# A change to a kernel

A Trainium2 kernel in raw Bass. Each change is traced through the code before it is run; then its result is given, and at the end why.

## The inputs

From the reference program:

~~~python
kernel_name = 'mk_prb_d1_jaxref_r8_a2012c'
_drawn_inputs = setup_inputs
def setup_inputs(seed: int=0):
    np.random.seed(seed)
    _w = jnp.asarray
    def _L0_attn_setup():
        import jax, jax.numpy as jnp
        import numpy as np
        NUM_HEADS = 16
        EPS = 1e-06
        def _phi(x):
            return jax.nn.elu(x) + 1.0
        key = jax.random.key(seed)
        ks = jax.random.split(key, 5)
        B, L, D = (4, 1024, 128)
        scale = 0.02
        return {'x': jax.random.normal(ks[0], (B, L, D), dtype=jnp.float32), 'Wq': jax.random.normal(ks[1], (D, D), dtype=jnp.float32) * scale, 'Wk': jax.random.normal(ks[2], (D, D), dtype=jnp.float32) * scale, 'Wv': jax.random.normal(ks[3], (D, D), dtype=jnp.float32) * scale, 'Wo': jax.random.normal(ks[4], (D, D), dtype=jnp.float32) * scale}
    _L0_attn_in = _L0_attn_setup()
    def _L0_ffn_setup():
        import jax, jax.numpy as jnp
        import numpy as np
        B, S, D, H, O, E, K = (4, 256, 128, 256, 128, 8, 2)
        key = jax.random.key(seed)
        ks = jax.random.split(key, 8)
        x = jax.random.normal(ks[0], (B, S, D), dtype=jnp.float32)
        gate_w = jax.random.uniform(ks[1], (E, D), dtype=jnp.float32, minval=-1, maxval=1) * np.sqrt(6.0 / D)
        gate_b = jnp.zeros((E,), dtype=jnp.float32)
        w1 = jax.random.uniform(ks[2], (E, D, H), dtype=jnp.float32, minval=-1, maxval=1) * np.sqrt(6.0 / D)
        b1 = jnp.zeros((E, H), dtype=jnp.float32)
        w2 = jax.random.uniform(ks[3], (E, H, O), dtype=jnp.float32, minval=-1, maxval=1) * np.sqrt(6.0 / H)
        b2 = jnp.zeros((E, O), dtype=jnp.float32)
        return {'x': x, 'gate_w': gate_w, 'gate_b': gate_b, 'w1': w1, 'b1': b1, 'w2': w2, 'b2': b2}
    _L0_ffn_in = _L0_ffn_setup()
    _d = {'L0_attn_x': _L0_attn_in['x'], 'L0_attn_Wq': _L0_attn_in['Wq'], 'L0_attn_Wk': _L0_attn_in['Wk'], 'L0_attn_Wv': _L0_attn_in['Wv'], 'L0_attn_Wo': _L0_attn_in['Wo'], 'L0_ffn_gate_w': _L0_ffn_in['gate_w'], 'L0_ffn_gate_b': _L0_ffn_in['gate_b'], 'L0_ffn_w1': _L0_ffn_in['w1'], 'L0_ffn_b1': _L0_ffn_in['b1'], 'L0_ffn_w2': _L0_ffn_in['w2'], 'L0_ffn_b2': _L0_ffn_in['b2']}
    _x0 = _d['L0_attn_x']
    _d['L0_attn_x'] = jax.random.normal(jax.random.fold_in(jax.random.key(seed), 1), (8, 256, 128), dtype=_x0.dtype)
    del _x0
    return _d
def setup_inputs(seed=0):
    import zlib
    import numpy as np
    out = dict(_drawn_inputs(seed))
    spreads = {'L0_ffn_gate_b': (0.0, 0.1), 'L0_ffn_b1': (0.0, 0.1), 'L0_ffn_b2': (0.0, 0.1)}
    factors = {'L0_attn_Wq': 8.0, 'L0_attn_Wk': 8.0, 'L0_attn_Wv': 8.0, 'L0_attn_Wo': 8.0}
    for name, (base, spread) in spreads.items():
        noise = np.random.default_rng([zlib.crc32(name.encode()), seed]).standard_normal(out[name].shape)
        drawn = base * np.exp(spread * noise) if base else spread * noise
        out[name] = jnp.asarray(drawn.astype(out[name].dtype))
    for name, factor in factors.items():
        out[name] = (out[name] * factor).astype(out[name].dtype)
    return out
~~~

## The kernel

This version passes the check below. Parts that the changes do not touch are left out, as marked.

~~~python
from contextlib import ExitStack
import numpy as np
import concourse.bass as bass
from concourse import mybir
F32 = mybir.dt.float32
F32R = mybir.dt.float32r
U32 = mybir.dt.uint32
ALU = mybir.AluOpType
ACT = mybir.ActivationFunctionType
AX_X = mybir.AxisListType.X
P = 128
HEADS = 16
TOP = 2
# ... lines 14 to 18 left out
    ident = np.eye(D, dtype=np.float32)
    same_head = (head[:, None] == head[None, :]).astype(np.float32)
    of_head = (head[:, None] == np.arange(HEADS)[None, :]).astype(np.float32)
    ramp = np.broadcast_to(np.arange(8, dtype=np.float32), (D, 8))
    return np.ascontiguousarray(np.concatenate([ident, same_head, of_head, ramp], axis=1))
def linear_attention_with_top2_experts(nc, x, wkvg, wq, wo, gate_b, w1, b1, w2, b2, consts, gates_dram, out):
    B, S, D = x.shape
    E, _, H = w1.shape
    T = B * S // P
    NBLK = T // 4
    BW = 4 * P
    R = S // P
    KC = H // P
    KVG = 2 * D + E
    NV = D + HEADS
    UNITS = E * NBLK
    PAIRS = E // 2
    UPP = 2 * NBLK
# ... lines 37 to 41 left out
    with ExitStack() as ctx:
        def sb(name, shape, dt=F32):
            return ctx.enter_context(nc.sbuf_tensor(name, shape, dt))
        def sem(name):
            return ctx.enter_context(nc.semaphore(name))
        x_tok = sb("x_tok", [P, T, D])
        xn = sb("xn", [P, T, D])
        x_hi = sb("x_hi", [P, T * P], F32R)
        x_lo = sb("x_lo", [P, T * P], F32R)
        cst = sb("cst", [P, D + NV + 8])
        wkvg_f = sb("wkvg_f", [P, KVG])
        wkvg_hi = sb("wkvg_hi", [P, KVG], F32R)
        wkvg_lo = sb("wkvg_lo", [P, KVG], F32R)
        wq_f = sb("wq_f", [P, D])
        wq_hi = sb("wq_hi", [P, D], F32R)
        wq_lo = sb("wq_lo", [P, D], F32R)
        wo_f = sb("wo_f", [P, D])
        gate_bias = sb("gate_bias", [P, E])
        b2_f = sb("b2_f", [P, E])
        w1_f = [sb(f"w1_f{i}", [P, H]) for i in range(2)]
        w2_f = [sb(f"w2_f{i}", [P, KC * D]) for i in range(2)]
        b1_f = [sb(f"b1_f{i}", [P, KC]) for i in range(2)]
        w1_hi = [sb(f"w1_hi{i}", [P, H], F32R) for i in range(2)]
        w1_lo = [sb(f"w1_lo{i}", [P, H], F32R) for i in range(2)]
        w2_hi = [sb(f"w2_hi{i}", [P, KC * D], F32R) for i in range(2)]
        w2_lo = [sb(f"w2_lo{i}", [P, KC * D], F32R) for i in range(2)]
# ... lines 68 to 75 stand in the diff
        vext = sb("vext", [P, T, NV])
        kv = sb("kv", [P, B, NV])
        den = sb("den", [P, T, HEADS])
        rden = sb("rden", [P, T, HEADS])
        att = sb("att", [P, T, D])
        attT = sb("attT", [P, T * P])
        logits = sb("logits", [P, T, E])
        top8 = sb("top8", [P, T, 8])
        idx8 = sb("idx8", [P, T, 8], U32)
        idxf = sb("idxf", [P, T, 8])
        shifted = sb("shifted", [P, T, E])
        expd = sb("expd", [P, T, E])
        expsum = sb("expsum", [P, T])
        rexpsum = sb("rexpsum", [P, T])
        is_first = sb("is_first", [P, T, E])
        is_second = sb("is_second", [P, T, E])
        picked = sb("picked", [P, T, E])
        gated = sb("gated", [P, T, E])
        gates = sb("gates", [P, E, T])
        gatesT = sb("gatesT", [P, P])
        gate_row = [sb(f"gate_row{i}", [P, T * P]) for i in range(2)]
        h_hi = [sb(f"h_hi{i}", [P, KC, BW], F32R) for i in range(2)]
        h_lo = [sb(f"h_lo{i}", [P, KC, BW], F32R) for i in range(2)]
        y = [sb(f"y{i}", [P, BW]) for i in range(4)]
        acc = sb("acc", [P, T * P])
        res = sb("res", [P, T, D])
        ident = cst[:, 0:D]
# ... lines 103 to 115 stand in the diff
        gate_b_in = sem("gate_b_in")
        b1_in = [sem(f"b1_in{i}") for i in range(2)]
        b2_in = sem("b2_in")
        wkvg_in = sem("wkvg_in")
        wq_in = sem("wq_in")
# ... lines 121 to 131 stand in the diff
        xn_pool_done = sem("xn_pool_done")
        xT_done = sem("xT_done")
        xhi_done = sem("xhi_done")
        xlo_done = sem("xlo_done")
# ... lines 136 to 139 left out
        w1_hi_done = sem("w1_hi_done")
        w1_split = sem("w1_split")
        w2_hi_done = sem("w2_hi_done")
        w2_split = sem("w2_split")
        q_done = sem("q_done")
        qneg_done = sem("qneg_done")
        qexp_done = sem("qexp_done")
        qf_done = sem("qf_done")
# ... lines 148 to 150 left out
        v_done = sem("v_done")
        kf_done = sem("kf_done")
        logits_done = sem("logits_done")
        kv_done = sem("kv_done")
        kvmask_done = sem("kvmask_done")
# ... lines 156 to 159 left out
        attT_done = sem("attT_done")
        attT_copied = sem("attT_copied")
        wo_done = sem("wo_done")
        residual_done = sem("residual_done")
        top_done = sem("top_done")
        idx_done = sem("idx_done")
        gate_step = sem("gate_step")
        exp_done = sem("exp_done")
        gates_done = sem("gates_done")
        gatesT_done = sem("gatesT_done")
        gatesT_copied = sem("gatesT_copied")
        gates_out = sem("gates_out")
        gate_row_in = [sem(f"gate_row_in{i}") for i in range(2)]
        l1_done = sem("l1_done")
        relu_done = sem("relu_done")
        hhi_done = sem("hhi_done")
        hlo_done = sem("hlo_done")
# ... lines 177 to 182 stand in the diff
        block = ctx.enter_context(nc.Block())
        def blk_cols(k):
            return slice(k * BW, (k + 1) * BW)
        def past(u, first):
            return not isinstance(u, int) or u >= first
        @block.sync
        def _(sp):
            for k in range(NBLK):
                sp.dma_start(x_tok[:, 4 * k:4 * k + 4, :].rearrange("p (b r) d -> p b r d", r=R),
                             x_view[:, 2 * k:2 * k + 2]).then_inc(x_in[k], 16)
            sp.dma_start(wo_f[:], wo).then_inc(wo_in, 16)
            def load_weights(e, par):
                sp.dma_start(w1_f[par][:], w1_rows[bass.ds(e * D, D), :]).then_inc(w1_in[par], 16)
                sp.dma_start(w2_f[par][:].rearrange("p (c o) -> p c o", c=KC), w2_view[:, bass.ds(e * KC, KC), :]
                             ).then_inc(w2_in[par], 16)
            def load_bias(e, par):
                sp.dma_start(b1_f[par][:], b1[bass.ds(e * P, P), :]).then_inc(b1_in[par], 16)
# ... lines 200 to 202 left out
            sp.wait_ge(gatesT_copied, 1)
            sp.dma_start(gates_dram, gatesT[:]).then_inc(gates_out, 16)
            sp.wait_ge(gates_out, 16)
            def load_gate_row(e, par):
                sp.dma_start(gate_row[par][:].rearrange("p (t c) -> p t c", c=P),
                             gates_dram[bass.ds(e * T, T), :].partition_broadcast(P)
                             ).then_inc(gate_row_in[par], 16)
            load_gate_row(0, 0)
            load_gate_row(1, 1)
            with sp.Fori(1, PAIRS) as p:
# ... lines 213 to 219 stand in the diff
                sp.wait_ge(res_done, k + 1)
                sp.dma_start(out_view[:, 2 * k:2 * k + 2],
                             res[:, 4 * k:4 * k + 4, :].rearrange("p (b r) d -> p b r d", r=R)
                             ).then_inc(out_written, 16)
            sp.wait_ge(out_written, 16 * NBLK)
# ... lines 225 to 232 stand in the diff
                nc.gpsimd.tensor_tensor(xn[:, ts, :], x_tok[:, ts, :], mean_var[:, ts, 0:1].to_broadcast([P, 4, D]),
                                        ALU.subtract).then_inc(centred, 1)
# ... lines 235 to 252 stand in the diff
            for f, hi, lo, arrived, hi_done, split in (
                    (wkvg_f, wkvg_hi, wkvg_lo, wkvg_in, wkvg_hi_done, wkvg_split),
                    (wq_f, wq_hi, wq_lo, wq_in, wq_hi_done, wq_split)):
                pool.wait_ge(arrived, 16)
                nc.gpsimd.tensor_tensor(hi[:], f[:], ones[:, 0:f.shape[1]], ALU.mult).then_inc(hi_done, 1)
# ... lines 258 to 271 stand in the diff
            pool.wait_ge(l2_done, 2 * NBLK)
            split_weights(3, 1, 2)
            for u in range(2 * NBLK, 3 * NBLK):
                accumulate(u, u)
            with pool.Fori(2, PAIRS) as p:
                for par in range(2):
                    pool.wait_ge(l1_done, (2 * p + par - 1) * NBLK * KC)
                    pool.wait_ge(l2_done, (2 * p + par - 1) * NBLK)
# ... lines 280 to 299 stand in the diff
            act.dma_start(cst[:], consts).then_inc(consts_in, 16)
            act.dma_start(wq_f[:], wq).then_inc(wq_in, 16)
# ... lines 302 to 355 stand in the diff
        def mask_kv(dve, k):
            dve.wait_ge(kv_done, k + 1)
            if k == 0:
                dve.wait_ge(consts_in, 16)
            nc.vector.tensor_tensor(kv[:, 2 * k:2 * k + 2, :],
                                    att_ps.rearrange("p (b n) -> p b n", b=2)[:, :, 0:NV],
                                    kv_mask.unsqueeze(1).to_broadcast([P, 2, NV]), ALU.mult
                                    ).then_inc(kvmask_done, 1)
        @block.vector
        def _(dve):
            def statistics(k):
                dve.wait_ge(x_in[k], 16)
                for t in range(4 * k, 4 * k + 4):
                    nc.vector.bn_stats(stats[:, t, :], x_tok[:, t, :]).then_inc(stats_done, 1)
# ... lines 370 to 381 stand in the diff
                dve.wait_ge(kexp_done, b + 1)
# ... lines 383 to 392 stand in the diff
                for t in (2 * b, 2 * b + 1):
                    nc.vector.max(top8[:, t, :], logits[:, t, :]).then_inc(top_done, 1)
                for t in (2 * b, 2 * b + 1):
                    dve.wait_ge(top_done, t + 1)
# ... lines 397 to 458 stand in the diff
                dve.wait_ge(num_done, b + 1)
                nc.vector.tensor_scalar(den[:, ts, :], both[:, :, D:NV], DEN_EPS, None, ALU.add
                                        ).then_inc(den_done, 1)
                dve.wait_ge(den_done, b + 1)
                nc.vector.reciprocal(rden[:, ts, :], den[:, ts, :]).then_inc(rden_done, 1)
                dve.wait_ge(rden_done, b + 1)
                for r in range(2):
                    t = 2 * b + r
                    last = nc.vector.tensor_tensor(
                        att[:, t, :].rearrange("p (h d) -> p h d", h=HEADS),
                        both[:, r, 0:D].rearrange("p (h d) -> p h d", h=HEADS),
                        rden[:, t, :].unsqueeze(2).to_broadcast([P, HEADS, D // HEADS]), ALU.mult)
                    last.then_inc(att_done, 1)
            def add_residual(k):
                dve.wait_ge(wo_done, k + 1)
                cols = x_tok[:, 4 * k:4 * k + 4, :]
                nc.vector.tensor_tensor(cols, cols, att_ps.rearrange("p (t d) -> p t d", t=4), ALU.add
# ... lines 476 to 484 stand in the diff
                par = j // NBLK % 2
# ... lines 486 to 511 stand in the diff
                    if j == 0:
                        gate_output(UPP * p - 1, UPP - 1, 2 * p - 1, p)
                    else:
                        gate_output(UPP * p + (j - 1), j - 1, 2 * p + (j - 1) // NBLK, p + 1)
            def finish(k):
                dve.wait_ge(fin_done, k + 1)
                nc.vector.tensor_tensor(res[:, 4 * k:4 * k + 4, :],
                                        fin_ps[k % 2].rearrange("p (t d) -> p t d", t=4),
# ... lines 520 to 525 stand in the diff
        @block.tensor
        def _(pe):
            def three(out_ap, lhs_hi, lhs_lo, rhs_hi, rhs_lo, start=True, stop=True):
# ... lines 529 to 559 stand in the diff
                    pe.wait_ge(ones_set, 2)
                else:
                    pe.wait_ge(kvmask_done, k)
                for b in range(2):
                    for r in range(2):
                        t = 4 * k + 2 * b + r
                        last = nc.tensor.matmul(att_ps[:, 256 * b:256 * b + NV], kf[:, t, :], vext[:, t, :],
                                                start=(r == 0), stop=(r == 1))
                last.then_inc(kv_done, 1)
            def numerator(b):
                pe.wait_ge(qf_done, b // 2 + 1)
                pe.wait_ge(kvmask_done, b // 2 + 1)
                if b >= 1:
                    pe.wait_ge(att_done, 2 * b)
                for r in range(2):
                    t = 2 * b + r
                    last = nc.tensor.matmul(num_ps[:, r * NV:(r + 1) * NV], qf[:, t * P:(t + 1) * P], kv[:, b, :],
                                            start=True, stop=True)
# ... lines 578 to 585 stand in the diff
            def project_out(k):
                if k == 0:
                    pe.wait_ge(wo_in, 16)
                pe.wait_ge(attT_copied, k + 1)
                for t in range(4):
                    last = nc.tensor.matmul(att_ps[:, t * P:(t + 1) * P], attT[:, (4 * k + t) * P:(4 * k + t + 1) * P],
                                            wo_f[:], start=True, stop=True)
                last.then_inc(wo_done, 1)
            def first_product(u, j, e):
# ... lines 595 to 654 stand in the diff
                    if j == 0:
                        second_product(UPP * p - 1, UPP - 1, 2 * p - 1)
# ... lines 657 to 663 stand in the diff
                    last = nc.tensor.transpose(fin_ps[k % 2][:, t * P:(t + 1) * P],
                                               acc[:, (4 * k + t) * P:(4 * k + t + 1) * P], ident)
                last.then_inc(fin_done, 1)
            turn_back(0)
            turn_back(1)
            second_product(UNITS - 1, UPP - 1, E - 1)
            turn_back(2)
            turn_back(3)
def kernel(L0_attn_x, L0_attn_Wq, L0_attn_Wk, L0_attn_Wv, L0_attn_Wo, L0_ffn_gate_w, L0_ffn_gate_b,
# ... lines 673 to 676 left out
    E, D, H = L0_ffn_w1.shape
    T = x.shape[0] * x.shape[1] // P
# ... lines 679 to 699 left out
~~~

## The check

Each version is built for the chip and then run in the instruction-level simulator with its race detector on. The run must end, and the outputs must be finite and agree with the reference within bounds. A version can fail by a data race, a semaphore race, a deadlock, NaN or inf, wrong values, a read of memory that it has not written, or a refusal by the build. The simulator fills memory that was never written with NaN and refuses most reads of bytes that still belong to an earlier tile.

## Change 1, to the kernel above

~~~diff
--- before.py
+++ after.py
@@ -68,8 +68,9 @@
         stats = sb("stats", [P, T, 6])
         mean_var = sb("mean_var", [P, T, 2])
         eps = sb("eps", [P, 1])
+        warm = sb("warm", [P, 1])
         ones = sb("ones", [P, KVG])
-        std = sb("std", [P, T])
+        minus_half = sb("minus_half", [P, 4])
         rstd = sb("rstd", [P, T])
         qf = sb("qf", [P, T * P])
         kf = sb("kf", [P, T, D])
@@ -103,13 +104,12 @@
         kv_mask = cst[:, D:D + NV]
         ramp = cst[:, D + NV:D + NV + 8]
         banks = ctx.enter_context(nc.psum_tensor("banks", [P, 8, 512], F32))
-        xT_ps = [banks[:, 0, :], banks[:, 7, :]]
-        q_ps = banks[:, 1, :]
-        kvg_ps = [banks[:, 2:4, :], banks[:, 4:6, :]]
+        h_ps = [banks[:, 0:2, :], banks[:, 2:4, :]]
+        y_ps = [banks[:, 4, :], banks[:, 5, :]]
         att_ps = banks[:, 6, :]
         num_ps = banks[:, 7, :]
-        h_ps = [banks[:, 0:2, :], banks[:, 2:4, :]]
-        y_ps = [banks[:, 4, :], banks[:, 5, :]]
+        kvg_ps = banks[:, 2:4, :]
+        turn_ps = banks[:, 5, :]
         fin_ps = [banks[:, 6, :], banks[:, 7, :]]
         x_in = [sem(f"x_in{k}") for k in range(NBLK)]
         consts_in = sem("consts_in")
@@ -121,11 +121,12 @@
         wo_in = sem("wo_in")
         w1_in = [sem(f"w1_in{i}") for i in range(2)]
         w2_in = [sem(f"w2_in{i}") for i in range(2)]
+        warm_done = sem("warm_done")
         eps_set = sem("eps_set")
         ones_set = sem("ones_set")
         stats_done = sem("stats_done")
         meanvar_done = sem("meanvar_done")
-        std_done = sem("std_done")
+        var_done = sem("var_done")
         rstd_done = sem("rstd_done")
         xn_done = sem("xn_done")
         centred = sem("centred")
@@ -177,6 +178,7 @@
         l2_done = sem("l2_done")
         gated_done = sem("gated_done")
         acc_done = sem("acc_done")
+        last_acc_done = sem("last_acc_done")
         fin_done = sem("fin_done")
         res_done = sem("res_done")
         out_written = sem("out_written")
@@ -213,7 +215,7 @@
                 for par in range(2):
                     sp.wait_ge(w2_split, 2 * p + par - 1)
                     load_weights(2 * p + par, par)
-                    sp.wait_ge(gated_done, (2 * p + par - 1) * NBLK)
+                    sp.wait_ge(acc_done, (2 * p + par - 1) * NBLK)
                     load_bias(2 * p + par, par)
                     load_gate_row(2 * p + par, par)
             for k in range(NBLK):
@@ -225,8 +227,19 @@
         @block.gpsimd
         def _(pool):
             nc.gpsimd.memset(eps[:], LN_EPS).then_inc(eps_set, 1)
+            nc.gpsimd.memset(minus_half[:], -0.5).then_inc(eps_set, 1)
             nc.gpsimd.memset(ones[:], 1.0).then_inc(ones_set, 1)
             nc.gpsimd.memset(vext[:, :, D:NV], 1.0).then_inc(ones_set, 1)
+            def inverse_deviation(k):
+                ts = slice(4 * k, 4 * k + 4)
+                pool.wait_ge(meanvar_done, 4 * k + 4)
+                if k == 0:
+                    pool.wait_ge(eps_set, 2)
+                nc.gpsimd.tensor_tensor(mean_var[:, ts, 1], mean_var[:, ts, 1], eps[:].to_broadcast([P, 4]), ALU.add
+                                        ).then_inc(var_done, 1)
+                pool.wait_ge(var_done, k + 1)
+                nc.gpsimd.tensor_tensor(rstd[:, ts], mean_var[:, ts, 1], minus_half[:], ALU.pow
+                                        ).then_inc(rstd_done, 1)
             def normalise(k):
                 ts = slice(4 * k, 4 * k + 4)
                 pool.wait_ge(rstd_done, k + 1)
@@ -235,18 +248,24 @@
                 pool.wait_ge(centred, k)
                 nc.gpsimd.tensor_tensor(xn[:, ts, :], xn[:, ts, :], rstd[:, ts].unsqueeze(2).to_broadcast([P, 4, D]),
                                         ALU.mult).then_inc(xn_pool_done, 1)
+            def split_one(e, par, rounds, f, hi, lo, arrived, hi_done, split):
+                pool.wait_ge(arrived, 16 * rounds)
+                nc.gpsimd.tensor_tensor(hi[:], f[:], ones[:, 0:f.shape[1]], ALU.mult).then_inc(hi_done, 1)
+                pool.wait_ge(hi_done, e + 1)
+                nc.gpsimd.tensor_tensor(lo[:], f[:], hi[:].bitcast(F32), ALU.subtract).then_inc(split, 1)
+            FIRST_OF = [(w1_f[i], w1_hi[i], w1_lo[i], w1_in[i], w1_hi_done, w1_split) for i in range(2)]
+            SECOND_OF = [(w2_f[i], w2_hi[i], w2_lo[i], w2_in[i], w2_hi_done, w2_split) for i in range(2)]
             def split_weights(e, par, rounds):
-                for f, hi, lo, arrived, hi_done, split in (
-                        (w1_f[par], w1_hi[par], w1_lo[par], w1_in[par], w1_hi_done, w1_split),
-                        (w2_f[par], w2_hi[par], w2_lo[par], w2_in[par], w2_hi_done, w2_split)):
-                    pool.wait_ge(arrived, 16 * rounds)
-                    nc.gpsimd.tensor_tensor(hi[:], f[:], ones[:, 0:f.shape[1]], ALU.mult).then_inc(hi_done, 1)
-                    pool.wait_ge(hi_done, e + 1)
-                    nc.gpsimd.tensor_tensor(lo[:], f[:], hi[:].bitcast(F32), ALU.subtract).then_inc(split, 1)
+                split_one(e, par, rounds, *FIRST_OF[par])
+                split_one(e, par, rounds, *SECOND_OF[par])
+            def gate_first(blk):
+                pool.wait_ge(gated_done, blk + 1)
+                pool.wait_ge(gate_row_in[0], 16)
+                cols = acc[:, blk_cols(blk)]
+                nc.gpsimd.tensor_tensor(cols, cols, gate_row[0][:, blk_cols(blk)], ALU.mult).then_inc(acc_done, 1)
             def accumulate(u, j):
                 pool.wait_ge(gated_done, u + 1)
-                if past(u, 2 * NBLK):
-                    pool.wait_ge(acc_done, u - 2 * NBLK + 1)
+                pool.wait_ge(acc_done, u - NBLK + 1)
                 cols = acc[:, blk_cols(j % NBLK)]
                 nc.gpsimd.tensor_tensor(cols, cols, y[j % 4][:], ALU.add).then_inc(acc_done, 1)
             pool.wait_ge(ones_set, 2)
@@ -258,14 +277,21 @@
                 pool.wait_ge(hi_done, 1)
                 nc.gpsimd.tensor_tensor(lo[:], f[:], hi[:].bitcast(F32), ALU.subtract).then_inc(split, 1)
                 if f is wkvg_f:
+                    inverse_deviation(0)
+                    inverse_deviation(1)
                     normalise(1)
-            normalise(2)
+                    split_one(0, 0, 1, *FIRST_OF[0])
+                    inverse_deviation(2)
+                    normalise(2)
+            split_one(0, 0, 1, *SECOND_OF[0])
+            inverse_deviation(3)
             normalise(3)
-            split_weights(0, 0, 1)
             split_weights(1, 1, 1)
             pool.wait_ge(l1_done, NBLK * KC)
             pool.wait_ge(l2_done, NBLK)
             split_weights(2, 0, 2)
+            for u in range(NBLK):
+                gate_first(u)
             for u in range(NBLK, 2 * NBLK):
                 accumulate(u, u)
             pool.wait_ge(l1_done, 2 * NBLK * KC)
@@ -280,20 +306,21 @@
                     split_weights(2 * p + par, par, p + 1)
                     for j in range(NBLK):
                         accumulate((2 * p + par - 1) * NBLK + j, j)
-            for u in range(UNITS - NBLK, UNITS):
+            for u in range(UNITS - NBLK, UNITS - 1):
                 accumulate(u, u)
         def act_relu_and_hi(act, u, j, rounds):
             i = j % 2
+            h = h_ps[i if past(u, NBLK) else 0]
             if j % NBLK == 0:
                 act.wait_ge(b1_in[j // NBLK % 2], 16 * rounds)
             for c in range(KC):
                 act.wait_ge(l1_done, u * KC + c + 1)
-                nc.scalar.activation(h_ps[i][:, c, :], h_ps[i][:, c, :], ACT.Relu,
+                nc.scalar.activation(h[:, c, :], h[:, c, :], ACT.Relu,
                                      bias=b1_f[j // NBLK % 2][:, c:c + 1]).then_inc(relu_done, 1)
                 act.wait_ge(relu_done, u * KC + c + 1)
                 if past(u, 2):
                     act.wait_ge(l2_done, u - 1)
-                nc.scalar.copy(h_hi[i][:, c, :], h_ps[i][:, c, :]).then_inc(hhi_done, 1)
+                nc.scalar.copy(h_hi[i][:, c, :], h[:, c, :]).then_inc(hhi_done, 1)
         @block.scalar
         def _(act):
             act.dma_start(wkvg_f[:], wkvg).then_inc(wkvg_in, 16)
@@ -302,54 +329,59 @@
             act.dma_start(gate_bias[:], gate_b.partition_broadcast(P)).then_inc(gate_b_in, 16)
             act.dma_start(b2_f[:], b2).then_inc(b2_in, 16)
             act.wait_ge(eps_set, 1)
-            def deviation(k):
-                act.wait_ge(meanvar_done, 4 * k + 4)
-                nc.scalar.activation(std[:, 4 * k:4 * k + 4], mean_var[:, 4 * k:4 * k + 4, 1], ACT.Sqrt,
-                                     bias=eps[:, 0:1]).then_inc(std_done, 1)
+            nc.scalar.activation(warm[:], eps[:], ACT.Exp).then_inc(warm_done, 1)
             def hi_of_x(k):
                 act.wait_ge(xT_done, k + 1)
-                nc.scalar.copy(x_hi[:, blk_cols(k)], xT_ps[k % 2]).then_inc(xhi_done, 1)
+                nc.scalar.copy(x_hi[:, blk_cols(k)], turn_ps).then_inc(xhi_done, 1)
             def exp_k_and_v(b):
                 ts = slice(2 * b, 2 * b + 2)
                 act.wait_ge(kvg_done, b + 1)
-                nc.scalar.activation(kf[:, ts, :], kvg_ps[b % 2][:, :, 0:D], ACT.Relu, scale=-1.0
+                nc.scalar.activation(kf[:, ts, :], kvg_ps[:, :, 0:D], ACT.Relu, scale=-1.0
                                      ).then_inc(kneg_done, 1)
-                nc.scalar.copy(vext[:, ts, 0:D], kvg_ps[b % 2][:, :, D:2 * D]).then_inc(v_done, 1)
+                nc.scalar.copy(vext[:, ts, 0:D], kvg_ps[:, :, D:2 * D]).then_inc(v_done, 1)
                 act.wait_ge(kneg_done, b + 1)
                 nc.scalar.activation(kf[:, ts, :], kf[:, ts, :], ACT.Exp, scale=-1.0).then_inc(kexp_done, 1)
             def exp_q(k):
                 act.wait_ge(q_done, k + 1)
-                nc.scalar.activation(qf[:, blk_cols(k)], q_ps, ACT.Relu, scale=-1.0).then_inc(qneg_done, 1)
+                nc.scalar.activation(qf[:, blk_cols(k)], turn_ps, ACT.Relu, scale=-1.0).then_inc(qneg_done, 1)
                 act.wait_ge(qneg_done, k + 1)
                 nc.scalar.activation(qf[:, blk_cols(k)], qf[:, blk_cols(k)], ACT.Exp, scale=-1.0
                                      ).then_inc(qexp_done, 1)
-            deviation(0)
-            deviation(1)
+            def copy_att(k):
+                act.wait_ge(attT_done, k + 1)
+                nc.scalar.copy(attT[:, blk_cols(k)], att_ps).then_inc(attT_copied, 1)
             hi_of_x(0)
-            deviation(2)
+            exp_k_and_v(0)
             hi_of_x(1)
-            deviation(3)
-            exp_k_and_v(0)
             exp_k_and_v(1)
-            hi_of_x(2)
+            act_relu_and_hi(act, 0, 0, 1)
             exp_q(0)
             exp_k_and_v(2)
+            hi_of_x(2)
             exp_k_and_v(3)
+            act_relu_and_hi(act, 1, 1, 1)
+            exp_q(1)
+            exp_k_and_v(4)
             hi_of_x(3)
-            exp_q(1)
-            for b in range(4, B):
-                exp_k_and_v(b)
+            exp_k_and_v(5)
+            act_relu_and_hi(act, 2, 2, 1)
+            exp_k_and_v(6)
+            exp_k_and_v(7)
             exp_q(2)
             act.wait_ge(gate_step, 1)
             nc.scalar.activation(expd[:], shifted[:], ACT.Exp).then_inc(exp_done, 1)
+            act_relu_and_hi(act, 3, 3, 1)
+            copy_att(0)
             exp_q(3)
             act.wait_ge(gatesT_done, 1)
-            nc.scalar.copy(gatesT[:], y_ps[0][:, 0:P]).then_inc(gatesT_copied, 1)
-            for u in range(UPP):
-                act_relu_and_hi(act, u, u, 1)
-                if u % 2 == 0:
-                    act.wait_ge(attT_done, u // 2 + 1)
-                    nc.scalar.copy(attT[:, blk_cols(u // 2)], att_ps).then_inc(attT_copied, 1)
+            nc.scalar.copy(gatesT[:], turn_ps[:, 0:P]).then_inc(gatesT_copied, 1)
+            copy_att(1)
+            act_relu_and_hi(act, 4, 4, 1)
+            act_relu_and_hi(act, 5, 5, 1)
+            copy_att(2)
+            act_relu_and_hi(act, 6, 6, 1)
+            act_relu_and_hi(act, 7, 7, 1)
+            copy_att(3)
             with act.Fori(1, PAIRS) as p:
                 for j in range(UPP):
                     act_relu_and_hi(act, UPP * p + j, j, p + 1)
@@ -370,12 +402,9 @@
                 for t in range(4 * k, 4 * k + 4):
                     dve.wait_ge(stats_done, t + 1)
                     nc.vector.bn_aggr(mean_var[:, t, :], stats[:, t, :]).then_inc(meanvar_done, 1)
-            def inverse_deviation(k):
-                dve.wait_ge(std_done, k + 1)
-                nc.vector.reciprocal(rstd[:, 4 * k:4 * k + 4], std[:, 4 * k:4 * k + 4]).then_inc(rstd_done, 1)
             def lo_of_x(k):
                 dve.wait_ge(xhi_done, k + 1)
-                nc.vector.tensor_tensor(x_lo[:, blk_cols(k)], xT_ps[k % 2], x_hi[:, blk_cols(k)].bitcast(F32),
+                nc.vector.tensor_tensor(x_lo[:, blk_cols(k)], turn_ps, x_hi[:, blk_cols(k)].bitcast(F32),
                                         ALU.subtract).then_inc(xlo_done, 1)
             def finish_k(b):
                 ts = slice(2 * b, 2 * b + 2)
@@ -383,10 +412,10 @@
                 dve.wait_ge(v_done, b + 1)
                 if b == 0:
                     dve.wait_ge(gate_b_in, 16)
-                nc.vector.tensor_tensor(logits[:, ts, :], kvg_ps[b % 2][:, :, 2 * D:KVG],
+                nc.vector.tensor_tensor(logits[:, ts, :], kvg_ps[:, :, 2 * D:KVG],
                                         gate_bias[:].unsqueeze(1).to_broadcast([P, 2, E]), ALU.add
                                         ).then_inc(logits_done, 1)
-                nc.vector.scalar_tensor_tensor(out=kf[:, ts, :], in0=kvg_ps[b % 2][:, :, 0:D], scalar=0.0,
+                nc.vector.scalar_tensor_tensor(out=kf[:, ts, :], in0=kvg_ps[:, :, 0:D], scalar=0.0,
                                                in1=kf[:, ts, :], op0=ALU.max, op1=ALU.add
                                                ).then_inc(kf_done, 1)
                 dve.wait_ge(logits_done, b + 1)
@@ -397,62 +426,9 @@
                     nc.vector.max_index(idx8[:, t, :], top8[:, t, :], logits[:, t, :]).then_inc(idx_done, 1)
             def finish_q(k):
                 dve.wait_ge(qexp_done, k + 1)
-                nc.vector.scalar_tensor_tensor(out=qf[:, blk_cols(k)], in0=q_ps, scalar=0.0,
+                nc.vector.scalar_tensor_tensor(out=qf[:, blk_cols(k)], in0=turn_ps, scalar=0.0,
                                                in1=qf[:, blk_cols(k)], op0=ALU.max, op1=ALU.add
                                                ).then_inc(qf_done, 1)
-            statistics(0)
-            statistics(1)
-            inverse_deviation(0)
-            dve.wait_ge(rstd_done, 1)
-            for t in range(4):
-                nc.vector.tensor_scalar(xn[:, t, :], x_tok[:, t, :], mean_var[:, t, 0:1], rstd[:, t:t + 1],
-                                        ALU.subtract, ALU.mult).then_inc(xn_done, 1)
-            inverse_deviation(1)
-            statistics(2)
-            inverse_deviation(2)
-            lo_of_x(0)
-            statistics(3)
-            inverse_deviation(3)
-            lo_of_x(1)
-            finish_k(0)
-            finish_k(1)
-            lo_of_x(2)
-            finish_q(0)
-            finish_k(2)
-            finish_k(3)
-            lo_of_x(3)
-            mask_kv(dve, 0)
-            finish_q(1)
-            finish_k(4)
-            finish_k(5)
-            mask_kv(dve, 1)
-            finish_k(6)
-            finish_k(7)
-            dve.wait_ge(top_done, T)
-            nc.vector.tensor_tensor(shifted[:], logits[:], top8[:, :, 0:1].to_broadcast([P, T, E]),
-                                    ALU.subtract).then_inc(gate_step, 1)
-            finish_q(2)
-            dve.wait_ge(idx_done, T)
-            nc.vector.tensor_copy(idxf[:, :, 0:TOP], idx8[:, :, 0:TOP]).then_inc(gate_step, 1)
-            dve.wait_ge(exp_done, 1)
-            nc.vector.reduce_sum(expsum[:], expd[:], AX_X).then_inc(gate_step, 1)
-            dve.wait_ge(gate_step, 2)
-            all_ramp = ramp.unsqueeze(1).to_broadcast([P, T, E])
-            dve.wait_ge(consts_in, 16)
-            nc.vector.tensor_tensor(is_first[:], all_ramp, idxf[:, :, 0:1].to_broadcast([P, T, E]),
-                                    ALU.is_equal).then_inc(gate_step, 1)
-            nc.vector.tensor_tensor(is_second[:], all_ramp, idxf[:, :, 1:2].to_broadcast([P, T, E]),
-                                    ALU.is_equal).then_inc(gate_step, 1)
-            dve.wait_ge(gate_step, 3)
-            nc.vector.reciprocal(rexpsum[:], expsum[:]).then_inc(gate_step, 1)
-            dve.wait_ge(gate_step, 5)
-            nc.vector.tensor_tensor(picked[:], is_first[:], is_second[:], ALU.add).then_inc(gate_step, 1)
-            dve.wait_ge(gate_step, 6)
-            nc.vector.tensor_tensor(gated[:], expd[:], rexpsum[:].unsqueeze(2).to_broadcast([P, T, E]),
-                                    ALU.mult).then_inc(gate_step, 1)
-            dve.wait_ge(gate_step, 8)
-            nc.vector.tensor_tensor(gates[:].rearrange("p e t -> p t e"), gated[:], picked[:], ALU.mult
-                                    ).then_inc(gates_done, 1)
             def divide(b):
                 ts = slice(2 * b, 2 * b + 2)
                 both = num_ps[:, 0:2 * NV].rearrange("p (r n) -> p r n", r=2)
@@ -476,9 +452,10 @@
                                         ).then_inc(residual_done, 1)
             def lo_of_h(u, j):
                 i = j % 2
+                h = h_ps[i if past(u, NBLK) else 0]
                 for c in range(KC):
                     dve.wait_ge(hhi_done, u * KC + c + 1)
-                    nc.vector.tensor_tensor(h_lo[i][:, c, :], h_ps[i][:, c, :], h_hi[i][:, c, :].bitcast(F32),
+                    nc.vector.tensor_tensor(h_lo[i][:, c, :], h[:, c, :], h_hi[i][:, c, :].bitcast(F32),
                                             ALU.subtract).then_inc(hlo_done, 1)
             def gate_output(u, j, e, rounds):
                 blk = j % NBLK
@@ -486,26 +463,101 @@
                 dve.wait_ge(l2_done, u + 1)
                 if blk == 0:
                     dve.wait_ge(gate_row_in[par], rounds * 16)
-                first = isinstance(u, int) and u < NBLK
                 if past(u, 2 * NBLK):
-                    dve.wait_ge(acc_done, u - 2 * NBLK + 1)
-                dst = acc[:, blk_cols(blk)] if first else y[j % 4][:]
-                nc.vector.scalar_tensor_tensor(out=dst, in0=y_ps[j % 2], scalar=b2_f[:, bass.ds(e, 1)],
+                    dve.wait_ge(acc_done, u - NBLK + 1)
+                nc.vector.scalar_tensor_tensor(out=y[j % 4][:], in0=y_ps[j % 2], scalar=b2_f[:, bass.ds(e, 1)],
                                                in1=gate_row[par][:, blk_cols(blk)], op0=ALU.add, op1=ALU.mult
                                                ).then_inc(gated_done, 1)
+            def normalise_first():
+                dve.wait_ge(rstd_done, 1)
+                for t in range(4):
+                    nc.vector.tensor_scalar(xn[:, t, :], x_tok[:, t, :], mean_var[:, t, 0:1], rstd[:, t:t + 1],
+                                            ALU.subtract, ALU.mult).then_inc(xn_done, 1)
+            def shift_logits():
+                dve.wait_ge(top_done, T)
+                nc.vector.tensor_tensor(shifted[:], logits[:], top8[:, :, 0:1].to_broadcast([P, T, E]),
+                                        ALU.subtract).then_inc(gate_step, 1)
+            def gate_values():
+                dve.wait_ge(idx_done, T)
+                nc.vector.tensor_copy(idxf[:, :, 0:TOP], idx8[:, :, 0:TOP]).then_inc(gate_step, 1)
+                dve.wait_ge(exp_done, 1)
+                nc.vector.reduce_sum(expsum[:], expd[:], AX_X).then_inc(gate_step, 1)
+                all_ramp = ramp.unsqueeze(1).to_broadcast([P, T, E])
+                dve.wait_ge(gate_step, 2)
+                nc.vector.tensor_tensor(is_first[:], all_ramp, idxf[:, :, 0:1].to_broadcast([P, T, E]),
+                                        ALU.is_equal).then_inc(gate_step, 1)
+                nc.vector.tensor_tensor(is_second[:], all_ramp, idxf[:, :, 1:2].to_broadcast([P, T, E]),
+                                        ALU.is_equal).then_inc(gate_step, 1)
+                dve.wait_ge(gate_step, 3)
+                nc.vector.reciprocal(rexpsum[:], expsum[:]).then_inc(gate_step, 1)
+                dve.wait_ge(gate_step, 5)
+                nc.vector.tensor_tensor(picked[:], is_first[:], is_second[:], ALU.add).then_inc(gate_step, 1)
+                dve.wait_ge(gate_step, 6)
+                nc.vector.tensor_tensor(gated[:], expd[:], rexpsum[:].unsqueeze(2).to_broadcast([P, T, E]),
+                                        ALU.mult).then_inc(gate_step, 1)
+                dve.wait_ge(gate_step, 8)
+                nc.vector.tensor_tensor(gates[:].rearrange("p e t -> p t e"), gated[:], picked[:], ALU.mult
+                                        ).then_inc(gates_done, 1)
+            def first_output(u):
+                dve.wait_ge(l2_done, u + 1)
+                if u == 0:
+                    dve.wait_ge(b2_in, 16)
+                nc.vector.tensor_scalar(acc[:, blk_cols(u)], y_ps[0], b2_f[:, 0:1], None, ALU.add
+                                        ).then_inc(gated_done, 1)
+            statistics(0)
+            statistics(1)
+            normalise_first()
+            statistics(2)
+            lo_of_x(0)
+            statistics(3)
+            finish_k(0)
+            lo_of_x(1)
+            finish_k(1)
+            lo_of_h(0, 0)
+            finish_q(0)
+            finish_k(2)
+            lo_of_x(2)
+            first_output(0)
+            finish_k(3)
+            mask_kv(dve, 0)
+            lo_of_h(1, 1)
+            finish_q(1)
+            finish_k(4)
+            lo_of_x(3)
+            divide(0)
+            first_output(1)
+            finish_k(5)
+            mask_kv(dve, 1)
+            lo_of_h(2, 2)
+            finish_k(6)
+            divide(1)
+            finish_k(7)
+            shift_logits()
             mask_kv(dve, 2)
+            finish_q(2)
+            gate_values()
+            first_output(2)
+            mask_kv(dve, 3)
+            divide(2)
+            lo_of_h(3, 3)
             finish_q(3)
-            mask_kv(dve, 3)
-            divide(0)
-            dve.wait_ge(b2_in, 16)
-            for u in range(UPP):
-                if u + 1 < B:
-                    divide(u + 1)
-                lo_of_h(u, u)
-                if u % 2 == 1:
-                    add_residual(u // 2)
-                if u >= 1:
-                    gate_output(u - 1, u - 1, (u - 1) // NBLK, 1)
+            divide(3)
+            first_output(3)
+            add_residual(0)
+            divide(4)
+            lo_of_h(4, 4)
+            add_residual(1)
+            divide(5)
+            lo_of_h(5, 5)
+            gate_output(4, 4, 1, 1)
+            divide(6)
+            lo_of_h(6, 6)
+            add_residual(2)
+            gate_output(5, 5, 1, 1)
+            divide(7)
+            lo_of_h(7, 7)
+            gate_output(6, 6, 1, 1)
+            add_residual(3)
             with dve.Fori(1, PAIRS) as p:
                 for j in range(UPP):
                     lo_of_h(UPP * p + j, j)
@@ -520,6 +572,10 @@
                                         x_tok[:, 4 * k:4 * k + 4, :], ALU.add).then_inc(res_done, 1)
             finish(0)
             gate_output(UNITS - 1, UPP - 1, E - 1, PAIRS)
+            dve.wait_ge(gated_done, UNITS)
+            dve.wait_ge(acc_done, UNITS - NBLK)
+            cols = acc[:, blk_cols(NBLK - 1)]
+            nc.vector.tensor_tensor(cols, cols, y[3][:], ALU.add).then_inc(last_acc_done, 1)
             finish(1)
             finish(2)
             finish(3)
@@ -529,31 +585,30 @@
                 nc.tensor.matmul(out_ap, lhs_hi, rhs_hi, start=start, stop=False)
                 nc.tensor.matmul(out_ap, lhs_hi, rhs_lo, start=False, stop=False)
                 return nc.tensor.matmul(out_ap, lhs_lo, rhs_hi, start=False, stop=stop)
-            def transpose_x(k):
+            def transpose_x(k, free, count):
                 if k == 0:
                     pe.wait_ge(consts_in, 16)
                 pe.wait_ge(xn_done, 4) if k == 0 else pe.wait_ge(xn_pool_done, k)
-                if k >= 2:
-                    pe.wait_ge(xlo_done, k - 1)
+                if count:
+                    pe.wait_ge(free, count)
                 for t in range(4):
-                    last = nc.tensor.transpose(xT_ps[k % 2][:, t * P:(t + 1) * P], xn[:, 4 * k + t, :], ident)
+                    last = nc.tensor.transpose(turn_ps[:, t * P:(t + 1) * P], xn[:, 4 * k + t, :], ident)
                 last.then_inc(xT_done, 1)
             def project_kvg(b):
                 if b == 0:
                     pe.wait_ge(wkvg_split, 1)
                 pe.wait_ge(xlo_done, b // 2 + 1)
-                if b >= 2:
-                    pe.wait_ge(kf_done, b - 1)
+                if b >= 1:
+                    pe.wait_ge(kf_done, b)
                 for r in range(2):
                     cols = slice((2 * b + r) * P, (2 * b + r + 1) * P)
-                    last = three(kvg_ps[b % 2][:, r, 0:KVG], x_hi[:, cols], x_lo[:, cols], wkvg_hi[:], wkvg_lo[:])
+                    last = three(kvg_ps[:, r, 0:KVG], x_hi[:, cols], x_lo[:, cols], wkvg_hi[:], wkvg_lo[:])
                 last.then_inc(kvg_done, 1)
-            def project_q(k):
+            def project_q(k, free, count):
                 if k == 0:
                     pe.wait_ge(wq_split, 1)
-                else:
-                    pe.wait_ge(qf_done, k)
-                three(q_ps, wq_hi[:], wq_lo[:], x_hi[:, blk_cols(k)], x_lo[:, blk_cols(k)]).then_inc(q_done, 1)
+                pe.wait_ge(free, count)
+                three(turn_ps, wq_hi[:], wq_lo[:], x_hi[:, blk_cols(k)], x_lo[:, blk_cols(k)]).then_inc(q_done, 1)
             def keys_values(k):
                 pe.wait_ge(kf_done, 2 * k + 2)
                 if k == 0:
@@ -578,8 +633,7 @@
                 last.then_inc(num_done, 1)
             def transpose_att(k):
                 pe.wait_ge(att_done, 4 * k + 4)
-                if k >= 1:
-                    pe.wait_ge(residual_done, k)
+                pe.wait_ge(residual_done, k) if k else pe.wait_ge(kvmask_done, NBLK)
                 for t in range(4):
                     last = nc.tensor.transpose(att_ps[:, t * P:(t + 1) * P], att[:, 4 * k + t, :], ident)
                 last.then_inc(attT_done, 1)
@@ -595,60 +649,87 @@
                 par, blk, i = j // NBLK % 2, j % NBLK, j % 2
                 if blk == 0:
                     pe.wait_ge(w1_split, e + 1)
-                if past(u, 2):
+                h = h_ps[i if past(u, NBLK) else 0]
+                if past(u, NBLK + 2):
                     pe.wait_ge(hlo_done, (u - 1) * KC)
+                elif u == NBLK + 1:
+                    pe.wait_ge(kf_done, B)
+                elif u:
+                    pe.wait_ge(hlo_done, u * KC)
                 for c in range(KC):
                     w = slice(c * P, (c + 1) * P)
-                    three(h_ps[i][:, c, :], w1_hi[par][:, w], w1_lo[par][:, w],
+                    three(h[:, c, :], w1_hi[par][:, w], w1_lo[par][:, w],
                           x_hi[:, blk_cols(blk)], x_lo[:, blk_cols(blk)]).then_inc(l1_done, 1)
             def second_product(u, j, e):
                 par, blk, i = j // NBLK % 2, j % NBLK, j % 2
                 if blk == 0:
                     pe.wait_ge(w2_split, e + 1)
-                if past(u, 2):
+                if past(u, NBLK + 2):
                     pe.wait_ge(gated_done, u - 1)
+                elif u == NBLK + 1:
+                    pe.wait_ge(gatesT_copied, 1)
+                elif u:
+                    pe.wait_ge(gated_done, u)
                 for c in range(KC):
                     w = slice(c * D, (c + 1) * D)
                     pe.wait_ge(hlo_done, u * KC + c + 1)
-                    last = three(y_ps[i], w2_hi[par][:, w], w2_lo[par][:, w], h_hi[i][:, c, :], h_lo[i][:, c, :],
+                    last = three(y_ps[i if past(u, NBLK) else 0], w2_hi[par][:, w], w2_lo[par][:, w], h_hi[i][:, c, :], h_lo[i][:, c, :],
                                  start=(c == 0), stop=(c == KC - 1))
                 last.then_inc(l2_done, 1)
-            transpose_x(0)
-            transpose_x(1)
+            transpose_x(0, xlo_done, 0)
             project_kvg(0)
+            transpose_x(1, xlo_done, 1)
             project_kvg(1)
-            transpose_x(2)
-            project_q(0)
+            first_product(0, 0, 0)
+            project_q(0, xlo_done, 2)
             project_kvg(2)
+            transpose_x(2, qf_done, 1)
+            second_product(0, 0, 0)
             project_kvg(3)
-            transpose_x(3)
             keys_values(0)
-            project_q(1)
+            first_product(1, 1, 0)
+            project_q(1, xlo_done, 3)
             project_kvg(4)
+            transpose_x(3, qf_done, 2)
+            numerator(0)
+            second_product(1, 1, 0)
             project_kvg(5)
             keys_values(1)
+            first_product(2, 2, 0)
             project_kvg(6)
+            numerator(1)
             project_kvg(7)
-            project_q(2)
             keys_values(2)
-            project_q(3)
+            project_q(2, xlo_done, 4)
+            second_product(2, 2, 0)
+            keys_values(3)
+            numerator(2)
+            first_product(3, 3, 0)
+            transpose_att(0)
+            project_q(3, qf_done, 3)
+            numerator(3)
+            second_product(3, 3, 0)
+            project_out(0)
             pe.wait_ge(gates_done, 1)
-            pe.wait_ge(kf_done, B)
-            nc.tensor.transpose(y_ps[0][:, 0:P], gates[:].rearrange("p e t -> p (e t)"), ident).then_inc(gatesT_done, 1)
-            keys_values(3)
-            numerator(0)
-            numerator(1)
-            pe.wait_ge(gatesT_copied, 1)
-            for u in range(UPP):
-                first_product(u, u, u // NBLK)
-                if u % 2 == 0:
-                    transpose_att(u // 2)
-                else:
-                    project_out(u // 2)
-                if u >= 1:
-                    second_product(u - 1, u - 1, (u - 1) // NBLK)
-                if u + 2 < B:
-                    numerator(u + 2)
+            pe.wait_ge(qf_done, 4)
+            nc.tensor.transpose(turn_ps[:, 0:P], gates[:].rearrange("p e t -> p (e t)"), ident).then_inc(gatesT_done, 1)
+            transpose_att(1)
+            numerator(4)
+            first_product(4, 4, 1)
+            project_out(1)
+            numerator(5)
+            first_product(5, 5, 1)
+            transpose_att(2)
+            second_product(4, 4, 1)
+            numerator(6)
+            first_product(6, 6, 1)
+            project_out(2)
+            second_product(5, 5, 1)
+            numerator(7)
+            first_product(7, 7, 1)
+            transpose_att(3)
+            second_product(6, 6, 1)
+            project_out(3)
             with pe.Fori(1, PAIRS) as p:
                 for j in range(UPP):
                     first_product(UPP * p + j, j, 2 * p + j // NBLK)
@@ -657,7 +738,10 @@
                     else:
                         second_product(UPP * p + (j - 1), j - 1, 2 * p + (j - 1) // NBLK)
             def turn_back(k):
-                pe.wait_ge(acc_done, UNITS - 2 * NBLK + k + 1)
+                if k < NBLK - 1:
+                    pe.wait_ge(acc_done, UNITS - NBLK + k + 1)
+                else:
+                    pe.wait_ge(last_acc_done, 1)
                 if k >= 2:
                     pe.wait_ge(res_done, k - 1)
                 for t in range(4):
~~~

### Trace

1. Hunks in order.
- SBUF: `warm` and `minus_half` are added and `std` goes.
- PSUM: `turn_ps` on bank 5 (also `y_ps[1]`), `kvg_ps` single on banks 2-3 (also `h_ps[1]`), `h_ps[0]` banks 0-1, `y_ps[0]` bank 4, `att_ps` 6, `num_ps` 7.
- Semaphores: `warm_done`, `var_done`, `last_acc_done`.
- Sync: reloads wait on `acc_done`.
- GpSimd: `inverse_deviation` by pow, `split_one`, `gate_first`, a new `accumulate` wait, the last unit dropped.
- ScalarE, VectorE, TensorE: units 0-3 are moved up into the attention phase; `first_output`, a final add on VectorE, `turn_back` waits.

2. Constants: T=16, NBLK=4, BW=512, KC=2, NV=144, KVG=264, UNITS=32, UPP=8, PAIRS=4, B=8. SBUF shrinks slightly (64 B out, 20 B in), so no sum is needed.

3. New GpSimd operands. `eps[:].to_broadcast([P, 4])`, `mean_var[:, ts, 1]` and `minus_half` are all [P,4] fp32 in SBUF; no PSUM is touched. `minus_half` and `eps` are guarded by `pool.wait_ge(eps_set, 2)`, and pow waits on `var_done`. The result is (var+eps)^-0.5, which replaces Sqrt plus reciprocal. The Trainium skill does not say whether GpSimd takes pow in a two-tensor form; nothing printed forbids it, so some doubt stays. ScalarE's `eps_set >= 1` is met first by the `eps` memset, which is issued before the other increment on the same in-order engine; `warm` is written but never read.

4. Does the in-place variance collide with another reader? `normalise_first` reads column 0 after `rstd_done >= 1`, by which time block 0's column 1 is finished. `statistics(2)` writes other t. Pool's `normalise(1)` follows `inverse_deviation(1)` and waits `rstd_done` 2 and `centred` 1. Closed.

5. Bank 5 in TensorE order: tx0; tx1 waits `xlo_done` 1; q0 waits `xlo_done` 2; tx2 waits `qf_done` 1; q1 waits `xlo_done` 3; tx3 waits `qf_done` 2; q2 waits `xlo_done` 4; q3 waits `qf_done` 3; the gates transpose waits `qf_done` 4. `lo_of_x` follows `xhi_done`, and `finish_q` follows `qexp_done`, so each count covers both ScalarE's and VectorE's read. Unit 5 is the first to use `y_ps[1]` and waits `gatesT_copied`. No two engines meet in bank 5.

6. Banks 2-3: `project_kvg(b)` waits `kf_done` b. `finish_k` waits `kexp_done` and `v_done`, and its logits read comes ahead of the kf operation on VectorE's FIFO. Unit 5 is the first on `h_ps[1]` and waits `kf_done` 8.

7. Banks 0-1: units 1-4 wait `hlo_done` 2u, so unit 4 waits 8, covering unit 3. Unit 6 waits 10 (unit 4 finished), unit 7 waits 12. Bank 4: units 1-4 wait `gated_done` u; unit 6 waits 5, covering unit 4. In the loop unit 8 waits `hlo_done` 14 and its second product `gated_done` 7, correct for alternating slots.

8. `h_hi[u%2]`: ScalarE waits `l2_done` u-1 from u=2, so unit u-2 was consumed; `h_lo` inherits that through `hhi_done`. Data for first products: unit 1 follows `xlo_done` 2, unit 2 follows kvg5 (`xlo_done` 3), unit 3 follows q2 (`xlo_done` 4). Covered.

9. Could the hand-made orders deadlock? Start: tx0, hi0, lo0, kvg0, fk0, tx1, hi1, lo1, kvg1, fk1, fp0, relu0, loh0, q0, fq0, kvg2, fk2. Then tx2 (`qf_done` 1), hi2, lo2, sp0, first_output(0), kvg3, fk3, kv0, mask0, fp1, loh1, q1, fq1, kvg4, fk4, tx3, hi3, lo3, num0, divide(0), sp1, first_output(1). Every item only needs earlier ones on its own queue.

10. Middle: kvg5, fk5, kv1, mask1, fp2, relu2 (`l2_done` 1), loh2, kvg6, fk6, num1, divide(1), kvg7, fk7, shift, kv2, mask2, q2, fq2. ScalarE computes `expd` after exp_q(2) with `gate_step` 1 already there, so `gate_values` ends. sp2 feeds first_output(2), kv3 feeds mask3, num2 feeds divide(2), fp3 feeds loh3. transpose_att(0) has `att_done` 4 and `kvmask_done` 4. copy_att(0), q3, fq3, num3, divide(3), sp3, first_output(3), project_out(0) and residual 0 follow.

11. Tail: gates transpose; ta1 needs `att_done` 8 and residual 1; num4, divide(4), fp4, loh4, po1, residual 1; num5, divide(5), fp5, relu5 (`l2_done` 4), loh5; ta2; sp4, gate_output(4); num6; fp6; po2; sp5; num7; fp7; ta3; sp6; po3. ta3 needs `att_done` 16 and residual 3, both reached earlier. No cycle.

12. Removed `consts_in` wait before `all_ramp`: `mask_kv(dve, 0)` earlier on VectorE still has it. `b2_in` moves into `first_output(0)`. The initial loads at lines 200 to 202 are left out; they stand ahead of the `gatesT_copied` wait.

13. Expert 0: `first_output` stores y+b2 in `acc`; `gate_first` waits `gated_done` blk+1 and `gate_row_in[0]` 16, then multiplies, giving (y+b2)*gate. `acc_done` reaches 4. `accumulate(4)` waits `acc_done` 1, so block 0 was gated.

14. `y` reuse: gate_output(8) waits `acc_done` 5, exactly the accumulate of unit 4, the previous owner of `y[0]`; unit 31 waits 28, covering unit 27. Units 4-7 use fresh slots.

15. Reload of `gate_row[0]` for expert 2 waits `acc_done` 4: pool's reads are over. Expert 3 waits 8, which needs gate_output(7), issued after lo_of_h(8). Unit 8 needs `b1_in[0]` 32, sent once `acc_done` is 4, and `w1_split` 3, which precedes `gate_first`. `load_weights(2)` precedes Sync's wait. Expert 4 waits 12, which pool reaches after split 3; split 4 then needs `l2_done` 12, available. Expert 7 waits 24. No cycle.

16. End: pool accumulates 28-30, so `acc_done` is 4+27=31. turn_back(0..2) wait 29, 30, 31. VectorE waits its own `gated_done` 32 and `acc_done` 28, adds `y[3]` to block 3, and turn_back(3) waits `last_acc_done`. finish(0) before gate_output(31) only needs turn_back(0), which precedes sp31.

17. Forecast: the riskiest new access is unit 5's second product into bank 5, shared with `turn_ps`; `pe.wait_ge(gatesT_copied, 1)` closes it. The remaining doubt is the pow operand on GpSimd. A pass is expected.

Verdict before the run: it passes the check (chance of passing: 86 in 100).

### Result

The version passed the check.

## Why change 1 passed

A near version failed with a data race:

~~~text
PsumBankConflict: PSUM bank conflict (core 0): Activation READ(banks) and the earlier PE WRITE(banks) both use PSUM bank 6, partitions 0-31, and nothing orders them: the earlier instruction is PE instruction #135 and engine Activation is only synchronized with PE instructions through #119.
Prior Instruction I-1360 :  PE Matmult out=[dt.float32@banks_set+3328:[[4096, 128], [1, 144]]] in=[dt.float32@vext_set+1584:[[2304, 128], [1, 144]], dt.float32@kf_set+1408:[[2048, 128], [1, 128]]] start_tensor_calc=False stop_tensor_calc=True tile_size=(128, 128) tile_position=(0, 0)  update:S[kv_done]++1
[cut]
~~~

From that version to this one:

~~~diff
--- before.py
+++ after.py
@@ -371,6 +371,6 @@
             act.wait_ge(gate_step, 1)
             nc.scalar.activation(expd[:], shifted[:], ACT.Exp).then_inc(exp_done, 1)
+            act_relu_and_hi(act, 3, 3, 1)
             copy_att(0)
-            act_relu_and_hi(act, 3, 3, 1)
             exp_q(3)
             act.wait_ge(gatesT_done, 1)
@@ -534,15 +534,15 @@
             finish_k(7)
             shift_logits()
+            mask_kv(dve, 2)
             finish_q(2)
             gate_values()
             first_output(2)
+            mask_kv(dve, 3)
+            divide(2)
             lo_of_h(3, 3)
-            mask_kv(dve, 2)
-            divide(2)
             finish_q(3)
+            divide(3)
+            first_output(3)
             add_residual(0)
-            first_output(3)
-            mask_kv(dve, 3)
-            divide(3)
             divide(4)
             lo_of_h(4, 4)
@@ -634,6 +634,5 @@
             def transpose_att(k):
                 pe.wait_ge(att_done, 4 * k + 4)
-                if k >= 1:
-                    pe.wait_ge(residual_done, k)
+                pe.wait_ge(residual_done, k) if k else pe.wait_ge(kvmask_done, NBLK)
                 for t in range(4):
                     last = nc.tensor.transpose(att_ps[:, t * P:(t + 1) * P], att[:, 4 * k + t, :], ident)
@@ -701,18 +700,18 @@
             numerator(1)
             project_kvg(7)
+            keys_values(2)
             project_q(2, xlo_done, 4)
+            second_product(2, 2, 0)
+            keys_values(3)
+            numerator(2)
+            first_product(3, 3, 0)
             transpose_att(0)
-            second_product(2, 2, 0)
-            first_product(3, 3, 0)
-            keys_values(2)
-            numerator(2)
             project_q(3, qf_done, 3)
+            numerator(3)
+            second_product(3, 3, 0)
             project_out(0)
-            second_product(3, 3, 0)
             pe.wait_ge(gates_done, 1)
             pe.wait_ge(qf_done, 4)
             nc.tensor.transpose(turn_ps[:, 0:P], gates[:].rearrange("p e t -> p (e t)"), ident).then_inc(gatesT_done, 1)
-            keys_values(3)
-            numerator(3)
             transpose_att(1)
             numerator(4)
~~~

The change moves expert 0's units into the attention phase, in between the work that shares bank 6. `att_ps` there serves `keys_values`, `mask_kv`, the `att` transposes, `copy_att`, `project_out` and `add_residual`, and this is where it could most easily have broken. In the passing version all four `keys_values` calls stand ahead of `transpose_att(0)` on TensorE, and `pe.wait_ge(residual_done, k) if k else pe.wait_ge(kvmask_done, NBLK)` makes the first transpose wait for all four mask reads. `copy_att(0)` waits `attT_done`, and the next writer, `project_out(0)`, waits `attT_copied`.

The near version issued `transpose_att(0)` before `keys_values(2)`, and that call waits only `kf_done` and `kvmask_done`. Nothing ordered its matmuls with `copy_att(0)`. The message names the write: `vext_set+1584` is 11 x 144 and `kf_set+1408` is 11 x 128, so t = 11, the last matmul of `keys_values(2)`, bank 6, column 256. The Activation read is `copy_att(0)`: on ScalarE only `copy_att` reads bank 6, and `copy_att(1)` waits for `transpose_att(1)`, which TensorE issues after that matmul. The deciding rule, two engines in one PSUM bank and quadrant must be ordered, comes from the message and the Trainium skill's PSUM page.

On a chip. No chip run of this version is shown, and a pass in the simulator leaves that open.

The trace in hindsight. The forecast was right. Steps 5 to 7 close banks 0 to 5 and steps 9 to 11 the absence of a cycle, but bank 6, where the near version failed, was never audited: step 10 notes `kvmask_done` 4 only as a wait that is met, and step 17 ranks bank 5 riskiest. Bank 7 has no audit either.

Step 9 is false in "Every item only needs earlier ones on its own queue": `first_output(0)` on VectorE waits `l2_done` from TensorE, and `numerator(0)` on TensorE waits `kvmask_done` from VectorE; the needed items stand earlier in the listed order, on other queues.

The result settles step 3's open door: the build and simulator took `ALU.pow` on GpSimd. Step 12 rested partly on left-out loads.

To carry over. When a change reorders work that shares one PSUM bank among several phases, list every writer and reader of that bank in the new order, and check that each new writer waits for the last reader on another engine.
